# A change to a kernel

A Trainium2 kernel in raw Bass for eight cores. Each change is traced through the code before it is run; then its result is given, and at the end why.

## The inputs

From the reference program:

~~~python
kernel_name = 'mk_recurrent_d2_jaxref_1024_1cded3'
~~~

The reference program's inputs, by name, type and shape, before any split over the cores:

~~~text
L0_attn_x: float32 [8, 2048, 1024]
L0_attn_Wq: float32 [16, 64, 1024]
L0_attn_bq: float32 [16, 64]
L0_attn_Wk: float32 [16, 64, 1024]
L0_attn_bk: float32 [16, 64]
L0_attn_Wv: float32 [16, 64, 1024]
L0_attn_bv: float32 [16, 64]
L0_ffn_w_gate: float32 [2816, 1024]
L0_ffn_w_up: float32 [2816, 1024]
L0_ffn_w_down: float32 [1024, 2816]
L1_attn_norm_w: float32 [1024]
L1_attn_A_w: float32 [1024, 1024]
L1_attn_A_b: float32 [1024]
L1_attn_B_w: float32 [1024, 1024]
L1_attn_C_w: float32 [1024, 1024]
L1_attn_D_w: float32 [1024, 1024]
L1_attn_out_w: float32 [1024, 1024]
L1_attn_out_b: float32 [1024]
L1_ffn_norm_weight: float32 [1024]
L1_ffn_gate_w: float32 [8, 1024]
L1_ffn_w1: float32 [8, 2048, 1024]
L1_ffn_b1: float32 [8, 2048]
L1_ffn_w2: float32 [8, 1024, 2048]
L1_ffn_b2: float32 [8, 1024]
~~~

## The kernel

This version passes the check below. Parts that the changes do not touch are left out, as marked.

~~~python
import itertools
import numpy as np
import ml_dtypes
import concourse.bass as bass
import concourse.mybir as mybir
from concourse.bass_types import AP
from concourse.bass_utils import run_bass_kernel_spmd
F32 = mybir.dt.float32
BF16 = mybir.dt.bfloat16
I32 = mybir.dt.int32
I16 = mybir.dt.int16
AF = mybir.ActivationFunctionType
ALU = mybir.AluOpType
AX = mybir.AxisListType
B, S, D = 8, 2048, 1024
NT = S // 128
ND = D // 128
# ... lines 18 to 23 left out
KB = 1024
# ... lines 25 to 43 left out
        self.which = which
# ... lines 45 to 54 left out
def run_block(nc, sems, narrative):
    with nc.Block() as block:
        @block.sync
        def _(e):
            narrative(Prog("sync", e, sems))
        @block.gpsimd
        def _(e):
            narrative(Prog("gpsimd", e, sems))
        @block.tensor
        def _(e):
            narrative(Prog("tensor", e, sems))
        @block.vector
        def _(e):
            narrative(Prog("vector", e, sems))
        @block.scalar
        def _(e):
# ... lines 71 to 73 left out
SEM_NAMES = ["sx0", "sx1", "sw0", "sw1", "sw2", "sw3", "gw0", "gw1", "gw2",
             "gw3", "gpd", "sac", "sb2", "ted", "ved", "sed", "std0", "std1",
             "stx0", "stx1", "pod", "scs", "zfs", "lxc", "bvs", "xls", "sls",
             "wdl", "tls", "zls", "zst", "tst", "tris", "obrs"]
SEM_GROUPS = {"rings": 8, "wfs": 4, "ows": 2, "xts": 8, "xrs": 3, "b2s": 2, "oss": 2, "gas": 4,
              "fin": 4, "wqs": 10, "lxs": 5, "lxg": 4, "wls": 3, "wss": 2, "sos": 2, "wgs": 6,
              "x1l": 2, "x1w": 2}
SEM_NAMES += [f"{g}{i}" for g, n in SEM_GROUPS.items() for i in range(n)]
class _NSWrap:
# ... lines 83 to 85 left out
    def alloc_sbuf_tensor(self, name, shape, dtype, **kw):
        return self._nc.alloc_sbuf_tensor(self._pfx + name, shape, dtype, **kw)
# ... lines 88 to 100 left out
def done_by(inst, ctr, n=1):
    inst.then_inc(ctr.h, n)
    return (ctr, ctr.bump(n))
def after(eng, *tokens):
    for t in tokens:
        if t is not None:
            eng.wait_ge(t[0].h, t[1])
def make_consts(nc):
# ... lines 109 to 142 left out
    for n in ("rstd", "c0", "a1", "c1", "a2", "c2", "rq", "m1", "m2", "mx", "wt1", "wt2"):
# ... lines 144 to 150 left out
    const("ps2", [128, NT], I32)
    const("cnt", [128, 1], F32)
    const("cry", [128, 4], F32)
    const("flag", [128, 1], I32)
    return cs, cur[0]
CAP = 640
# ... lines 157 to 163 stand in the diff
    x_h = dram["x1"]
    w_h = dram["wabcd_t"]
    o_h = dram["out"]
    xs_h = dram["xs"]
    os_h = dram["os"]
    w1_h = dram["w1T"]
# ... lines 170 to 174 left out
    mv, bst, rstd, c0, a1, c1, a2, c2, rq = (cs[n] for n in (
        "mv", "bs1", "rstd", "c0", "a1", "c1", "a2", "c2", "rq"))
    nn, sq, rr, lg, pw, mneg = (cs[n] for n in ("nn", "sq", "rr", "lg", "pw", "mneg"))
    m1, m2, mx, wt1, wt2, ps1, ps2, cnt, flag = (cs[n] for n in (
        "m1", "m2", "mx", "wt1", "wt2", "ps1", "ps2", "cnt", "flag"))
    W8 = NT * NE
    def place(name, shape, dtype, off):
        return nc.alloc_sbuf_tensor_at(pfx + name, shape, dtype, offset=off)
    zTa = big
    hTa = big + 32 * KB
    ra = big + 64 * KB
    qa = big + 128 * KB
    assert qa + 64 * KB <= SBUF_END, qa + 64 * KB
    zT = place("zT", [128, NT * D], BF16, zTa)
    hT = place("hT", [128, ND * S], BF16, hTa)
    tall = place("tall", [128, NT * D], BF16, big + 132 * KB)
    ta, oh1, oh2, rk = (place(n, [128, W8], F32, qa + 64 * KB + 512 * i)
                        for i, n in enumerate(("ta", "oh1", "oh2", "rk")))
    msk = place("msk", [128, W8], BF16, qa + 66 * KB)
    obr = place("obr", [1, D], BF16, qa + 62 * KB)
    ring = [place(f"ring{i}", [128, 4096], BF16, ra + 8 * KB * (3, 4, 5, 6, 7, 0, 1, 2)[i])
            for i in range(8)]
    hTe = place("hTe", [128, 16 * CAP], BF16, qa)
    b2b = [place(f"b2b{i}", [128, D], F32, qa + (20 + 4 * i) * KB) for i in range(2)]
    ost = [place(f"ost{i}", [128, D], F32, qa + (28 + 4 * i) * KB) for i in range(2)]
    xTe = [place(f"xTe{i}", [128, ND * CAP], BF16, qa + (46 - 10 * i) * KB)
           for i in range(2)]
    xrow = [place(f"xrow{i}", [128, D], BF16, qa + (56 + 2 * i) * KB) for i in range(3)]
    def gate_set(tag, goff, woff, foff):
        gs = {}
        for k, n in enumerate("abcd"):
            gs[n] = [place(f"g{n}{tag}{i}", [128, 512], F32,
                           goff + (4 * k + 2 * i) * KB) for i in range(2)]
        gs["wb"] = [place(f"wb{tag}{i}", [128, 4 * D], BF16, o) for i, o in enumerate(woff)]
        gs["wf"] = [place(f"wf{tag}{i}", [128, D], F32, o) for i, o in enumerate(foff)]
        return gs
# ... lines 211 to 226 stand in the diff
        return AP(b.tensor, b.offset, [list(b.ap[0]), [1, n], [0, w]])
    def r3(t):
        return t[:].rearrange("p (t e) -> p t e", e=NE)
    def rc3(k):
        b = rcs[:]
        return AP(b.tensor, b.offset + k * NE, [list(b.ap[0]), [0, NT], [1, NE]])
# ... lines 233 to 235 left out
    def start(p, bank, fb_free, bufs, k_nw2, k_id, k_pw):
        V, A, T, G, Y = p.ve, p.se, p.te, p.gp, p.sy
# ... lines 238 to 241 left out
        k_tri = done_by(G.dma_start(out=tri[:], in_=dram["tri"].ap()), p.tris, 16)
# ... lines 243 to 245 left out
        k_gw = done_by(V.tensor_tensor(
            gws[:].rearrange("p (j e) -> p j e", e=NE),
            gwf[:].rearrange("p (j e) -> p j e", e=NE), b3(nw2a, ND, NE),
            ALU.mult), p.ved)
# ... lines 250 to 256 left out
        def norm(t, x_, k_x1, k_x1f):
# ... lines 258 to 265 left out
            V.tensor_scalar(mneg[:, 0:1], mean, -1.0, None, ALU.mult)
            V.tensor_scalar(rr[:, 0:1], var, 1e-5, None, ALU.add)
# ... lines 268 to 270 left out
            V.tensor_tensor(sq[:, 1:2], var, sq[:, 0:1], ALU.mult)
            V.drain()
            V.tensor_scalar(rr[:, 1:2], sq[:, 1:2], 1e-5, None, ALU.add)
            V.tensor_scalar(rr[:, 2:3], sq[:, 1:2], 1e-6, None, ALU.add)
            k = done_by(V.tensor_scalar(rr[:, 3:4], sq[:, 1:2], 1e-5, None, ALU.add), p.ved)
            after(G, k, k_pw)
            k = done_by(G.tensor_tensor(nn[:], rr[:], pw[:], ALU.pow), p.pod)
            yield
            after(A, k)
            def scaled(out, in_, by):
                return A.activation(out, in_, AF.Identity, scale=by)
            A.activation(rstd[:, col], nn[:, 0:1], AF.Identity, scale=1.0)
# ... lines 283 to 285 left out
            k = done_by(scaled(c0[:, col], mneg[:, 0:1], nn[:, 0:1]), p.sed)
            after(A, k)
            scaled(c1[:, col], c0[:, col], nn[:, 1:2])
            k = done_by(scaled(c2[:, col], c0[:, col], nn[:, 2:3]), p.sed)
            after(A, k, k_ztr.get(t - 1))
            k_z = done_by(A.activation(zb[:], x_[:], AF.Identity, bias=c1[:, col],
                                       scale=a1[:, col]), p.sed)
            after(A, k_t.get(t - 1))
            k_x1f[t] = done_by(A.activation(xr[:], x_[:], AF.Identity, bias=c2[:, col],
                                            scale=a2[:, col]), p.sed)
            after(G, k_x1f[t], k_tst.get(t - 1), k_nw2 if t == 0 else None)
            k_t[t] = done_by(G.tensor_tensor(tb[:], xr[:], nw2b[:], ALU.mult), p.pod)
# ... lines 298 to 300 left out
            yield
# ... lines 302 to 313 left out
            yield
# ... lines 315 to 322 left out
            fb_free[b] = k_lg[t] = done_by(V.tensor_scalar(
                lg[:, t * NE:(t + 1) * NE], pq[b][:, 0:NE], rq[:, col], None, ALU.mult),
                p.ved)
            yield
        ab_tok = {}
# ... lines 328 to 331 left out
        def load_abcd(nk, w, gs, *room):
            i = wf_n.get(id(gs), 0)
            wf_n[id(gs)] = i + 1
            sl = i % len(gs["wf"])
            after(Y, wf_free.get((id(gs), sl)), *room)
            k_wf[nk, w] = sl, done_by(Y.dma_start(out=gs["wf"][sl][:], in_=w_h.ap()[nk, w]),
                                      p.wfs[sl], 16)
        def cast_abcd(nk, w, gs, *room):
            wb = gs["wb"][nk % len(gs["wb"])]
            sl, k = k_wf[nk, w]
            after(V, k, ab_free.get(nk - len(gs["wb"])), *room)
            wf_free[id(gs), sl] = ab_tok[nk, w] = done_by(V.tensor_tensor(
                wb[:, w * D:(w + 1) * D].rearrange("p (j n) -> p j n", j=ND),
                gs["wf"][sl][:].rearrange("p (j n) -> p j n", j=ND), b3(nwa, ND, 128),
                ALU.mult), p.ved)
        k_bank = {}
# ... lines 348 to 353 stand in the diff
            after(Y, k_zst[4 * c + 3], k_zst[4 * c + 2], *room)
# ... lines 355 to 366 stand in the diff
                    inst = T.matmul(bank[:], wb[:, w * D + j * 128: w * D + (j + 1) * 128],
                                    strided_ap(zT, ch * 4 * D + j * 128,
# ... lines 369 to 386 stand in the diff
                    else:
                        inst = A.activation(g_[:], bank[:], AF.Sigmoid)
# ... lines 389 to 395 stand in the diff
                    V.drain()
                    if nk < K0:
                        V.tensor_copy(cry[:, nk:nk + 1], carry[nk])
# ... lines 399 to 408 stand in the diff
        def load_piece():
            k = piece_next[0]
            if k >= 8 * NE:
                return
            piece_next[0] += 1
            e, i = k // 8, k % 8
            if k >= 8:
                after(G, piece_free[k - 8])
# ... lines 417 to 425 left out
                    [:, 4 * q:4 * q + 4, :]
            piece_tok[k] = done_by(G.dma_start(out=d_, in_=s_), sem, 16)
        l1 = L1()
        l1.norm = norm
        l1.k_bank = k_bank
        l1.load_z = load_z
# ... lines 432 to 439 stand in the diff
            after(Y, k_dn, k_lg[last], k_t[last], k_zst[last], k_zst[last - 1],
                  k_xst[last], k_xst[last - 1])
            for c in range(4):
                after(Y, k_tst[4 * c + 3])
                k_tl[c] = done_by(Y.dma_start(
                    out=tall[:, c * 4 * D:(c + 1) * 4 * D].rearrange("p (t d) -> p t d", t=4),
                    in_=dram["trow"].ap()[c * 512:(c + 1) * 512, :]
                    .rearrange("(t p) d -> p t d", p=128)), p.xts[4 + c], 16)
            after(G, k_dn)
            k_cast = done_by(G.dma_start(out=obr[:], in_=dram["outb_row"].ap()), p.obrs, 16)
            def top(src, one, best):
# ... lines 451 to 454 left out
                V.tensor_tensor(r3(rk), r3(rk), rc3(0), ALU.mult)
# ... lines 456 to 460 left out
            after(V, k_lg[last])
            top(lg, oh1, m1)
            V.scalar_tensor_tensor(ta[:], oh1[:], -1e30, lg[:], ALU.mult, ALU.add)
            V.drain()
            top(ta, oh2, m2)
            k_m = done_by(V.tensor_tensor(msk[:], oh1[:], oh2[:], ALU.add), p.ved)
# ... lines 467 to 475 stand in the diff
                                start=False, stop=(s == NT - 1))
            done_by(inst, p.ted)
            ctp = pq[6]
            for tc in range(NT):
                inst = T.matmul(ctp[:, 0:NE], ones[:], msk[:, tc * NE:(tc + 1) * NE],
                                start=(tc == 0), stop=(tc == NT - 1))
            k_rk = done_by(inst, p.ted)
            after(V, k_rk)
            V.tensor_scalar(ta[:], rkp[:, 0:W8], float(CAP), 1e6, ALU.is_ge, ALU.mult)
            V.tensor_tensor(r3(rk), rkp[:, 0:W8].rearrange("p (t e) -> p t e", e=NE),
                            rc3(1), ALU.add)
            V.tensor_reduce(cnt[:], ctp[:, 0:NE], axis=AX.X, op=ALU.max)
            V.drain()
            V.tensor_tensor(rk[:], rk[:], ta[:], ALU.add)
            V.tensor_scalar(flag[:], cnt[:], float(CAP), None, ALU.is_gt)
            V.drain()
            V.tensor_tensor(oh1[:], oh1[:], rk[:], ALU.mult)
            V.tensor_tensor(oh2[:], oh2[:], rk[:], ALU.mult)
            V.drain()
            V.tensor_reduce(m1[:], r3(oh1), axis=AX.X, op=ALU.add)
            V.tensor_reduce(m2[:], r3(oh2), axis=AX.X, op=ALU.add)
            V.drain()
            V.tensor_copy(ps1[:], m1[:])
            k_pos = done_by(V.tensor_copy(ps2[:], m2[:]), p.ved)
            last_slot = G.to_reg(SLOTS - 1)
            after(G, k_pos, k_fill)
            for tc in range(NT):
                after(G, k_tl[tc // 4])
                for ps in (ps1, ps2):
                    k_sc = done_by(G.indirect_dma_start(
# ... lines 506 to 513 stand in the diff
            V.tensor_scalar(wt1[:], wt2[:], 1.0, None, ALU.add)
            V.drain()
# ... lines 516 to 522 stand in the diff
            n_row = [0]
            blocks = [(e, blk) for e in range(NE) for blk in range(NBLK)]
            k_row = {}
            def load_rows():
                k = n_row[0]
                if k == len(blocks):
# ... lines 529 to 549 stand in the diff
            k_b2 = {}
            b2_free = {}
            def load_b2(e):
                after(Y, b2_free.get(e - 2), k_sc if e < 2 else None)
                k_b2[e] = done_by(Y.dma_start(
                    out=b2b[e % 2][:],
                    in_=b2_h.ap()[:, e * D:(e + 1) * D].partition_broadcast(128)),
# ... lines 557 to 566 stand in the diff
            k_mm2 = {}
            k_o = {}
            ost_n = [0]
            for e in range(NE):
                load_b2(e)
                if e == NE - 1:
                    k_room = xrow_free[(NE * NBLK - 1) % 3]
                    for w in (3, 1, 0, 2):
                        load_abcd(K0, w, g2nd, k_room)
                    for w in (3, 1, 0, 2):
                        cast_abcd(K0, w, g2nd, k_room)
                after(T, k_xT[e])
                for hc in range(16):
# ... lines 580 to 582 left out
                    after(T, k_bank.get(b), k_bank.get(b + 1))
# ... lines 584 to 591 left out
                    k_mm = done_by(inst, p.ted)
                    if hc % 4 == 3:
                        piece_free[e * 8 + hc // 4] = k_mm
                        load_piece()
                    after(A, k_mm, k_sc if e == 0 and hc == 0 else None)
                    k_bank[b] = k_bank[b + 1] = k_h[e] = done_by(A.activation(
                        hTe[:, hc * CAP:(hc + 1) * CAP].rearrange("p (n c) -> p n c", n=2),
                        two_banks(b), AF.Gelu, bias=b1s[:, e * 16 + hc: e * 16 + hc + 1]),
# ... lines 600 to 603 left out
                for blk in range(NBLK):
                    o_ = ost[ost_n[0] % 2]
                    k_o_free = k_o.get(ost_n[0] - 2)
                    for half in range(2):
                        b = 4 + (blk % 2) * 2 + half
                        after(T, k_mm2.get(b))
                        for hc in range(16):
                            inst = T.matmul(
                                pq[b][:],
                                hTe[:, hc * CAP + blk * 128: hc * CAP + (blk + 1) * 128],
                                ring[4 + hc // 4][:, (hc % 4) * D + half * 512:
                                                  (hc % 4) * D + (half + 1) * 512],
                                start=(hc == 0), stop=(hc == 15))
                        k_mm = done_by(inst, p.ted)
                        after(V, k_mm, k_b2[e])
                        if half == 0:
                            after(V, k_o_free, k_sc if e == 0 and blk == 0 else None)
                        k_mm2[b] = done_by(V.tensor_tensor(
                            o_[:, half * 512:(half + 1) * 512], pq[b][:],
                            b2b[e % 2][:, half * 512:(half + 1) * 512], ALU.add), p.ved)
                    s0 = e * CAP + blk * 128
                    after(Y, k_mm2[b])
# ... lines 626 to 628 left out
                    if e + 1 < NE:
                        turn_rows(e + 1, blk)
                        load_rows()
                b2_free[e] = k_mm2[b]
                for q in range(4):
                    piece_free[e * 8 + 4 + q] = k_mm
                for q in range(4):
                    load_piece()
# ... lines 637 to 687 stand in the diff
                k_ow[i] = done_by(G.dma_start(
# ... lines 689 to 700 stand in the diff
                if nk == ND - 2:
                    load_ow(0, ab_free[nk])
                    load_ow(1, ab_tok[ND - 1, 2])
            k_ab = ab_free[ND - 1]
            k_ps = {}
# ... lines 706 to 712 stand in the diff
                    k_x2[tc] = done_by(Y.dma_start(
                        out=xt2[tc % 4][:], in_=x_h.ap()[tc * 128:(tc + 1) * 128, :]),
                        p.xts[tc % 4], 16)
            for tc in range(3):
                load_x(tc)
# ... lines 718 to 730 stand in the diff
                        inst = T.matmul(pq[b][:], hT[:, j * S + tc * 128: j * S + (tc + 1) * 128],
                                        owT[j // 4][:, (j % 4) * D + half * 512: (j % 4) * D + (half + 1) * 512],
                                        start=False, stop=(j == ND - 1))
                    k_y = done_by(inst, p.ted)
                    after(V, k_y, k_n)
                    o_ = ot[r][:, half * 512:(half + 1) * 512]
                    k_ps[b] = done_by(V.tensor_tensor(o_, pq[b][:], o_, ALU.add), p.ved)
                V.drain()
                after(V, k_gy[tc])
                k_m = done_by(V.tensor_tensor(ot[r][:], ot[r][:], gy[:, tc * D:(tc + 1) * D],
                                              ALU.mult), p.ved)
                after(G, k_m, k_x2[tc])
                k_x2f[tc] = done_by(G.tensor_tensor(ot[r][:], ot[r][:], xt2[r][:], ALU.add),
                                    p.pod)
                after(Y, k_x2f[tc])
                k_st[tc] = done_by(Y.dma_start(out=o_h.ap()[tc * 128:(tc + 1) * 128, :],
                                               in_=ot[r][:]), p.fin[r], 16)
            after(Y, *(k_st[NT - 4 + i] for i in range(4)))
            return flag
        l1.rest = rest
# ... lines 751 to 753 left out
def make_l0(nc, dram, pq, psum, cs, big, make_l1_, pfx="a_"):
    x_h = dram["x"]
# ... lines 756 to 759 left out
    def place(name, shape, dtype, off):
        return nc.alloc_sbuf_tensor_at(pfx + name, shape, dtype, offset=off)
# ... lines 762 to 765 left out
    w_at = big
# ... lines 767 to 808 left out
    def narrative(p):
        V, A, T, G, Y = p.ve, p.se, p.te, p.gp, p.sy
        for t, h in ((ident, "ident"), (negm, "negm")):
            k_id = done_by(G.dma_start(out=t[:], in_=dram[h].ap()), p.gpd, 16)
# ... lines 813 to 817 left out
        for i, (n, g, col, w) in enumerate(pieces):
            k_w[n, g] = done_by(G.dma_start(
# ... lines 820 to 822 left out
            if (n, g) == ("v", 0):
                k_bv = done_by(G.dma_start(
# ... lines 825 to 830 left out
        def load_x(i):
# ... lines 832 to 834 left out
            k_ld[i] = done_by(Y.dma_start(out=(xf + [xt2])[n][:],
                                          in_=x_h.ap()[i * 128:(i + 1) * 128, :]), p.lxs[n], 16)
# ... lines 837 to 847 left out
        def bn(i):
# ... lines 849 to 856 left out
            k = done_by(V.tensor_scalar(ve0[:, i:i + 1], mv0[:, 2 * i + 1:2 * i + 2], 1e-5,
                                        None, ALU.add), p.ved)
            after(G, k, k_pw)
            k = done_by(G.tensor_tensor(rs0[:, i:i + 1], ve0[:, i:i + 1], pw[:, 0:1],
                                        ALU.pow), p.pod)
            yield
            after(V, k)
            k_st[i] = done_by(V.scalar_tensor_tensor(
                nm0[:, i:i + 1], mv0[:, 2 * i:2 * i + 1], -1.0, rs0[:, i:i + 1],
                ALU.mult, ALU.mult), p.ved)
# ... lines 867 to 882 left out
        def norm_tile(i):
            buf = (xf + [xt2])[x_buf(i)]
            after(A, k_ld[i], k_st[i], k_tr.get(i - 2))
            k_xf[i] = done_by(A.activation(xnb[i % 2][:], buf[:], AF.Identity,
                                           bias=nm0[:, i:i + 1], scale=rs0[:, i:i + 1]),
                              p.sed)
        def turn_tile(i):
# ... lines 890 to 892 left out
            assert c < 2 or all(tag in done for tag, _ in chunk_tasks(c - 2))
            after(T, k_xf[i], k_id if i == 0 else None)
            for j in range(ND):
                inst = T.transpose(bk[:, j * 128:(j + 1) * 128],
                                   xnb[i % 2][:, j * 128:(j + 1) * 128], ident[:])
                if j == 3:
                    yield
# ... lines 900 to 904 left out
            yield
        def qk_group(which, c, hp):
# ... lines 907 to 910 left out
            for j in range(ND):
# ... lines 912 to 915 left out
                if j % 2 == 1 and j < ND - 1:
                    yield
# ... lines 918 to 920 left out
            if which == "q":
                after(A, qk_last.get(c - 2))
                fb_free[b] = k_q[c, hp] = done_by(A.activation(
                    dst[:, hp * 512:(hp + 1) * 512], pq[b], AF.Identity,
                    bias=bqs[:, hp:hp + 1], scale=0.125), p.sed)
            else:
                fb_free[b] = k_k[c, hp] = done_by(A.activation(
                    dst[:, hp * S + c * 512: hp * S + (c + 1) * 512], pq[b], AF.Identity,
                    bias=bks[:, hp:hp + 1], scale=1.0), p.sed)
            yield
# ... lines 931 to 980 left out
        k_row = {}
# ... lines 982 to 1028 left out
        def x_norm(t):
            after(A, k_ld[t])
            k_xf[t] = done_by(A.activation(qb[2][:, 0:D], qb[2][:, 0:D], AF.Identity,
                                           bias=nm0[:, t:t + 1], scale=rs0[:, t:t + 1]), p.sed)
# ... lines 1033 to 1042 left out
        def load_unit(u):
            if u < len(units):
                src, w, _ = units[u]
# ... lines 1046 to 1049 left out
        def turn_unit(u, k):
            _, w, dst = units[u]
# ... lines 1052 to 1071 left out
        def quant_units():
            load_unit(0)
            load_unit(1)
            k_m = {}
# ... lines 1076 to 1123 left out
        gs = [bn(i) for i in range(4)]
# ... lines 1125 to 1315 left out
        l1 = new_l1(p, bank, fb_free, dict(zb=zb, zTt=zTt, tb=tb, xr=xr, nw2b=nw2b), k_nw2, k_id, k_pw)
# ... lines 1317 to 1320 left out
        k_hT = {}
        k_dn = {}
# ... lines 1323 to 1328 left out
        k_gs = {}
        k_xst = {}
        k_sbf = {}
        def x_turn(t):
# ... lines 1333 to 1340 left out
            fb_free[b] = k_xqT[t] = done_by(A.activation(xqT[t % 2][:], bk, AF.Identity,
                                                         scale=1.0), p.sed)
        def gate_up(t, s):
# ... lines 1344 to 1348 left out
            for half in range(2):
                after(T, k_h.get((half, s % 2)))
                for j in range(ND):
                    inst = T.matmul(pq[b + half][:, 0:w], xqT[t % 2][:, j * 128:(j + 1) * 128],
                                    strided_ap(wg, (2 * i0 + half) * D + j * 128,
# ... lines 1354 to 1356 left out
                if half == 0:
# ... lines 1358 to 1364 left out
            k_h[1, s % 2] = k_g[hf] = done_by(V.tensor_tensor(d_, pq[b + 1][:, 0:w], d_,
                                                              ALU.mult), p.ved)
        def h_turn(t, hf):
# ... lines 1368 to 1370 left out
            for c0, n in ((11 * hf, 8), (11 * hf + 8, 3)):
                b = bank()
                bk = pq[b].bitcast(BF16)
                for c in range(n):
                    o0 = (c0 + c - 11 * hf) * 128
# ... lines 1376 to 1378 left out
                after(A, k, k_dn.get(t - 1))
                fb_free[b] = k_hT[t] = done_by(A.activation(
                    hqT[:, c0 * 128:(c0 + n) * 128], bk[:, 0:n * 128], AF.Identity, scale=1.0),
                    p.sed)
        def tail_loads(t):
# ... lines 1384 to 1388 left out
            after(Y, k_x1f.get(t - 2), k_xst.get(t - 2))
            k_x1l[t] = done_by(Y.dma_start(out=x1t[t % 2][:],
                                           in_=x_h.ap()[t * 128:(t + 1) * 128, :]),
                               p.x1l[t % 2], 16)
        def down(t, half):
            after(T, k_hT[t], k_wd if t == 0 else None, k_gs.get(t - 1))
            for c in range(NI):
                inst = T.matmul(pq[4 + half], hqT[:, c * 128:(c + 1) * 128],
                                strided_ap(wd, half * 4 * FFN_I + c * 128,
                                           [[FFN_I, 4], [1, 128]]),
                                start=(c == 0), stop=(c == NI - 1))
            k_dn[t] = done_by(inst, p.ted)
        def gate_silu(t):
            after(A, k_dn[t], k_sg.get(t - 1))
            k_gs[t] = done_by(A.activation(gb[:], psum[:, 2048:3072], AF.Silu), p.sed)
        def residual(t):
            after(V, k_gs[t], k_sl[t])
            k_sbf[t] = k = done_by(V.tensor_tensor(gb[:], gb[:], sb[:], ALU.mult), p.ved)
            after(G, k, k_x1l[t])
            k_sg[t] = k_x1[t] = done_by(G.tensor_tensor(x1t[t % 2][:], x1t[t % 2][:], gb[:],
                                                        ALU.add), p.pod)
        def x1_store(t):
            after(Y, k_x1[t])
            k_xst[t] = done_by(Y.dma_start(out=x1_h.ap()[t * 128:(t + 1) * 128, :],
                                           in_=x1t[t % 2][:]), p.x1w[t % 2], 16)
        k_zero = done_by(G.memset(zt[:], 0.0), p.pod)
# ... lines 1415 to 1428 left out
        k_fill = None
        for t in range(NT):
            prev, more, done_, last_ = t > 0, t + 1 < NT, t > 1, t == NT - 1
            nrm = l1.norm(t - 2, x1t[t % 2], k_x1, k_x1f) if done_ else iter(())
            if done_:
                gate_silu(t - 2)
# ... lines 1435 to 1468 left out
            k_fill = zero_piece(t - 2) or k_fill
            next(nrm, None)
# ... lines 1471 to 1477 left out
            next(nrm, None)
# ... lines 1479 to 1487 left out
            next(nrm, None)
# ... lines 1489 to 1491 left out
            next(nrm, None)
            k_c[1] = quant_c(k, 1, HW)
        l1.k_bank.update({0: k_h[0, 0], 1: k_h[1, 0], 2: k_h[0, 1], 3: k_h[1, 1]})
        t = NT - 1
        gate_silu(t - 1)
# ... lines 1497 to 1505 left out
        l1.group(0, 0)
        nrm = l1.norm(t - 1, x1t[(t - 1) % 2], k_x1, k_x1f)
        next(nrm)
# ... lines 1509 to 1514 left out
        next(nrm)
        next(nrm)
        down(t, 1)
        next(nrm)
        gate_silu(t)
        residual(t)
        after(G, k_dn[t])
        for i in range(3):
            l1.load_piece()
        x1_store(t)
        l1.cast_w(1, 0)
        l1.cast_w(1, 2)
        l1.load_w(2, 3)
        l1.load_w(2, 1)
# ... lines 1529 to 1545 stand in the diff
    p.ve.bn_stats(stt[:, 6:12], xtile[:, 512:1024])
    p.ve.drain()
    p.ve.bn_aggr(stt[:, 12:14], stt[:, 0:12])
    p.ve.drain()
    p.ve.tensor_scalar(stt[:, 14:15], stt[:, 13:14], eps, None, ALU.add) \
        .then_inc(p.ved.h, 1)
# ... lines 1552 to 1558 left out
    p.ve.scalar_tensor_tensor(stt[:, 12:13], stt[:, 12:13], -1.0,
                              stt[:, 15:16], ALU.mult, ALU.mult) \
# ... lines 1561 to 1563 left out
    inst = p.se.activation(xn_out, xtile, AF.Identity,
                           bias=stt[:, 12:13], scale=stt[:, 15:16])
    if out2 is not None:
        inst = p.se.activation(out2, xtile, AF.Identity,
                               bias=stt[:, 12:13], scale=stt[:, 15:16])
    return inst
def make_l1_attn(nc, dram, pq, pfx="c_"):
    x_h = dram["x1"]
# ... lines 1572 to 1587 left out
    owT = nc.alloc_sbuf_tensor("owT", [128, ND * D], BF16)
# ... lines 1589 to 1592 left out
    obr = nc.alloc_sbuf_tensor("obr", [1, D], BF16)
# ... lines 1594 to 1603 left out
    def narrative(p):
# ... lines 1605 to 1612 left out
        for j in range(ND):
            p.gp.dma_start(out=owT[:, j * D:(j + 1) * D],
# ... lines 1615 to 1623 left out
        for (dst, row) in ((nwb, nwr), (obb, obr)):
            for vh in range(2):
# ... lines 1626 to 1633 left out
                p.se.activation(dst[:, vh * 512:(vh + 1) * 512], bank[:],
                                AF.Identity, scale=1.0).then_inc(p.sed.h, 1)
                se_bc.append(p.sed.bump())
# ... lines 1637 to 1644 left out
        for i in range(NT):
# ... lines 1646 to 1649 left out
            p.sy.dma_start(out=xt[sl][:], in_=x_h.ap()[i * 128:(i + 1) * 128, :]) \
# ... lines 1651 to 1657 left out
            se_xn.append(p.sed.bump())
# ... lines 1659 to 1667 left out
            p.ve.tensor_scalar(stt[:, 1:2], stt[:, 0:1], 1.0 / D, 1e-5,
                               ALU.mult, ALU.add).then_inc(p.ved.h, 1)
# ... lines 1670 to 1680 left out
            p.ve.tensor_tensor(tmp[:], xn1t[sl][:], nwb[:], ALU.mult) \
# ... lines 1682 to 1684 left out
            p.se.activation(xn2b[sl][:], tmp[:], AF.Identity,
                            scale=stt[:, 2:3]).then_inc(p.sed.h, 1)
# ... lines 1687 to 1689 left out
            ve_x2.append(p.ved.v)
# ... lines 1691 to 1699 left out
            te_tr.append(p.ted.bump())
# ... lines 1701 to 1704 left out
            ve_evac.append(p.ved.bump())
# ... lines 1706 to 1712 left out
        for nk in range(ND):
# ... lines 1714 to 1726 left out
            for w in range(4):
                for ch in range(4):
                    bank = pq[(w * 4 + ch) % 2]
                    if not (nk == 0 and w == 0 and ch < 2):
                        p.te.wait_ge(p.sed.h, se_ev[(w * 4 + ch - 2) % 100]
                                     if False else se_gprev2)
                    for j in range(ND):
                        inst = p.te.matmul(
                            bank[:],
                            wsl[sl][:, (w * ND + j) * 128:(w * ND + j + 1) * 128],
                            xn2T[:, j * S + ch * 512: j * S + (ch + 1) * 512],
# ... lines 1738 to 1741 left out
                    if w == 0:
                        p.se.wait_ge(p.ved.h, ve_dbprev) if ve_dbprev else None
                        p.se.activation(ga[:, ch * 512:(ch + 1) * 512], bank[:],
                                        AF.Sigmoid, bias=ab_sb[:, nk:nk + 1]) \
                            .then_inc(p.sed.h, 1)
                    elif w == 1:
                        p.se.activation(gb_[:, ch * 512:(ch + 1) * 512], bank[:],
                                        AF.Identity, scale=1.0).then_inc(p.sed.h, 1)
                    elif w == 2:
                        p.se.activation(gc[:, ch * 512:(ch + 1) * 512], bank[:],
                                        AF.Sigmoid).then_inc(p.sed.h, 1)
                    else:
                        p.se.activation(gd[:, ch * 512:(ch + 1) * 512], bank[:],
                                        AF.Sigmoid).then_inc(p.sed.h, 1)
# ... lines 1756 to 1765 left out
            p.ve.tensor_tensor(hT[:, nk * S:(nk + 1) * S], gc[:], hs_[:],
                               ALU.mult).then_inc(p.ved.h, 1)
# ... lines 1768 to 1771 left out
        for tc in range(NT):
            sl = tc % 2
            b0 = pq[2 + (tc % 2) * 2]
# ... lines 1775 to 1821 left out
def make_l1_ffn(nc, dram, pq, pfx="d_"):
    x_h = dram["x1"]
# ... lines 1824 to 1860 left out
    def narrative(p):
# ... lines 1862 to 1880 left out
        for vh in range(2):
# ... lines 1882 to 1887 left out
            p.se.activation(nwb[:, vh * 512:(vh + 1) * 512], bank[:],
                            AF.Identity, scale=1.0).then_inc(p.sed.h, 1)
# ... lines 1890 to 1895 left out
        for i in range(NT):
# ... lines 1897 to 1912 left out
            p.ve.tensor_scalar(stt[:, 1:2], stt[:, 0:1], 1.0 / D, 1e-6,
                               ALU.mult, ALU.add).then_inc(p.ved.h, 1)
# ... lines 1915 to 1929 left out
            p.se.activation(tb[sl][:], tmp[:], AF.Identity,
                            scale=stt[:, 2:3]).then_inc(p.sed.h, 1)
# ... lines 1932 to 1951 left out
        for tc in range(NT):
# ... lines 1953 to 1964 left out
            p.se.activation(gl[:, tc * NE:(tc + 1) * NE], bank[:, 0:NE],
                            AF.Identity, scale=1.0).then_inc(p.sed.h, 1)
# ... lines 1967 to 1969 left out
        for tc in range(NT):
# ... lines 1971 to 1986 left out
            p.se.activation(gsc[:, 4:12], g8, AF.Exp, bias=gsc[:, 2:3]) \
# ... lines 1988 to 1990 left out
            p.ve.tensor_tensor(c8, c8, gsc[:, 4:12], ALU.mult)
            p.ve.drain()
            p.ve.tensor_reduce(gsc[:, 12:13], c8, axis=AX.X, op=ALU.add)
# ... lines 1994 to 1996 left out
            p.ve.tensor_scalar(c8, c8, gsc[:, 12:13], None, ALU.mult) \
# ... lines 1998 to 2006 left out
        for e in range(NE):
# ... lines 2008 to 2014 left out
            for q in range(4):
# ... lines 2016 to 2025 left out
                w1qv.append((sq, sq.bump(16)))
# ... lines 2027 to 2035 left out
            for vh in range(2):
# ... lines 2037 to 2041 left out
                p.se.activation(b2b[:, vh * 512:(vh + 1) * 512], bank[:],
                                AF.Identity, scale=1.0).then_inc(p.sed.h, 1)
                se_b2prev = p.sed.bump()
            for hf in range(4):
# ... lines 2046 to 2048 left out
                for hc in range(NHC2):
# ... lines 2050 to 2067 left out
                    p.se.activation(
                        hTh[:, hc * 512:(hc + 1) * 512],
                        bank[:], AF.Gelu, bias=b1s[:, e * 16 + hc: e * 16 + hc + 1]) \
# ... lines 2071 to 2076 left out
                for tr in range(4):
                    tc = hf * 4 + tr
                    for dh in range(2):
# ... lines 2080 to 2100 left out
                        p.ve.scalar_tensor_tensor(a_sl, bank[:], ce, a_sl,
                                                  ALU.mult, ALU.add)
                        p.ve.drain()
                        p.ve.scalar_tensor_tensor(
                            a_sl, b2b[:, dh * 512:(dh + 1) * 512], ce, a_sl,
                            ALU.mult, ALU.add).then_inc(p.ved.h, 1)
# ... lines 2107 to 2116 left out
        for tc in range(NT):
# ... lines 2118 to 2123 left out
            p.sy.dma_start(out=xt[sl][:], in_=x_h.ap()[tc * 128:(tc + 1) * 128, :]) \
# ... lines 2125 to 2144 left out
            p.ve.tensor_tensor(otb[sl][:], s1b[sl][:], tdst, ALU.mult)
            p.ve.drain()
            p.ve.tensor_tensor(otb[sl][:], xt[sl][:], otb[sl][:], ALU.add) \
# ... lines 2148 to 2173 left out
def build_fused():
# ... lines 2175 to 2186 left out
    base = nc.sbuf_base
    narrC = make_l1_attn(nc, dram, pq)
    nc.sbuf_base = base
    narrD = make_l1_ffn(nc, dram, pq)
    nc.sbuf_base = base
    cs, big = make_consts(nc)
# ... lines 2193 to 2200 stand in the diff
            phase_barrier(p)
            narrD(p)
    run_block(nc, sems, narrative)
    return nc
def _prep_inputs(inputs):
    x = np.ascontiguousarray(np.asarray(inputs["L0_attn_x"], dtype=np.float32))
# ... lines 2207 to 2278 left out
~~~

## The check

Each version is built for the chip and then run in the instruction-level simulator with its race detector on. The run must end, and the outputs must be finite and agree with the reference within bounds. A version can fail by a data race, a semaphore race, a deadlock, NaN or inf, wrong values, a read of memory that it has not written, or a refusal by the build. The simulator fills memory that was never written with NaN and refuses most reads of bytes that still belong to an earlier tile.

## Change 1, to the kernel above

~~~diff
--- before.py
+++ after.py
@@ -157,7 +157,7 @@
 NBLK = CAP // 128
 SLOTS = NE * CAP
 HALF = CAP // 2
-K0 = 3
+K0 = 4
 class L1:
     pass
 def make_l1(nc, dram, pq, cs, big, spare, pfx="e_"):
@@ -211,16 +211,18 @@
     cry = cs["cry"]
     fin = qa + 68352
     assert fin + 8 * KB <= SBUF_END
-    g1st = gate_set("p", hTa + 12 * KB, [big + (60 + 8 * i) * KB for i in range(K0)],
+    g1st = gate_set("p", hTa + 12 * KB, [big + (60 + 8 * i) * KB for i in range(3)],
                     (spare, hTa + 8 * KB, big + 84 * KB))
-    g2nd = gate_set("q", qa, (qa + 36 * KB, qa + 46 * KB),
+    g2nd = gate_set("q", qa, (qa + 46 * KB, qa + 36 * KB),
                     (qa + 54 * KB, qa + 58 * KB, fin, fin + 4 * KB))
+    ga3 = [place(f"ga3{i}", [128, 512], F32, fin + 2 * i * KB) for i in range(2)]
+    sg = place("sg", [128, D], F32, qa + 32 * KB)
     gy = place("gy", [128, NT * D], F32, ra)
     gb0 = [place(f"gb0{i}", [128, D], F32, qa + (16 + 8 * i) * KB) for i in range(2)]
     gb1 = [place(f"gb1{i}", [128, D], F32, qa + (20 + 8 * i) * KB) for i in range(2)]
     xt2 = [place(f"xt2{i}", [128, D], F32, zTa + i * 4 * KB) for i in range(4)]
     ot = [place(f"ot{i}", [128, D], F32, zTa + (16 + i * 4) * KB) for i in range(4)]
-    owT = [place(f"owT{i}", [128, ND * D // 2], BF16, qa + (36 + 18 * i) * KB)
+    owT = [place(f"owT{i}", [128, ND * D // 2], BF16, qa + (46 + 8 * i) * KB)
            for i in range(2)]
     def b3(t, n, w):
         b = t[:]
@@ -348,6 +350,7 @@
         k_g = {n: {} for n in "abcd"}
         n_ch = [0]
         k_hT = {}
+        k_hs = {}
         k_zl = {}
         carry = {}
         def load_z(c, *room):
@@ -355,12 +358,13 @@
             k_zl[c] = done_by(Y.dma_start(out=zT[:, c * 4 * D:(c + 1) * 4 * D],
                                           in_=dram["z_img"].ap()[:, c * 4 * D:(c + 1) * 4 * D]),
                               p.xts[c], 16)
-        def group(nk, ch, gs):
+        def group(nk, ch, gs, *room):
             wb = gs["wb"][nk % len(gs["wb"])]
             r = n_ch[0] % 2
             n_ch[0] += 1
+            b0 = 4 * r if nk >= K0 else 0
             for n, w in (("d", 3), ("b", 1), ("a", 0), ("c", 2)):
-                b = "dbac".index(n)
+                b = b0 + "dbac".index(n)
                 bank = pq[b]
                 after(T, k_bank.get(b), ab_tok[nk, w], k_zl[ch])
                 for j in range(ND):
@@ -369,18 +373,19 @@
                                                [[D, 4], [1, 128]]),
                                     start=(j == 0), stop=(j == ND - 1))
                 k_mm = done_by(inst, p.ted)
-                g_ = gs[n][r]
+                g_ = ga3[r] if (n, nk) == ("a", 3) else gs[n][r]
                 if n == "b":
                     after(V, k_mm, k_g["d"][r])
                     k_bank[b] = k_g["b"][r] = done_by(V.tensor_tensor(
                         g_[:], bank[:], gs["d"][r][:], ALU.mult), p.ved)
                     V.drain()
+                    yield
                     continue
                 if n == "d":
                     after(A, k_mm, k_g["b"].get(r))
                     inst = A.activation(g_[:], bank[:], AF.Sigmoid)
                 else:
-                    after(A, k_mm, k_hT.get(r))
+                    after(A, k_mm, k_hT.get(r), *room)
                     if n == "a":
                         inst = A.activation(g_[:], bank[:], AF.Sigmoid,
                                             bias=abs_[:, nk:nk + 1])
@@ -389,7 +394,7 @@
                 k_bank[b] = k_g[n][r] = done_by(inst, p.sed)
                 if n == "a":
                     after(V, k_g["a"][r])
-                    V.tensor_tensor_scan(gs["b"][r][:], gs["a"][r][:], gs["b"][r][:],
+                    V.tensor_tensor_scan(gs["b"][r][:], g_[:], gs["b"][r][:],
                                          zcol[:] if ch == 0 else carry[nk],
                                          ALU.mult, ALU.add)
                     carry[nk] = gs["b"][r][:, 511:512]
@@ -399,10 +404,14 @@
                         carry[nk] = cry[:, nk:nk + 1]
                 elif n == "c":
                     after(V, k_g["c"][r])
-                    k_hT[r] = done_by(V.tensor_tensor(
+                    k_hT[r] = k_hs[nk, ch] = done_by(V.tensor_tensor(
                         hT[:, nk * S + ch * 512: nk * S + (ch + 1) * 512],
                         gs["c"][r][:], gs["b"][r][:], ALU.mult), p.ved)
+                yield
             ab_free[nk] = k_mm
+        def whole(*a):
+            for _ in group(*a):
+                pass
         piece_tok = {}
         piece_free = {}
         piece_next = [0]
@@ -432,8 +441,9 @@
         l1.load_piece = load_piece
         l1.load_w = lambda nk, w, *room: load_abcd(nk, w, g1st, *room)
         l1.cast_w = lambda nk, w, *room: cast_abcd(nk, w, g1st, *room)
-        l1.group = lambda nk, ch: group(nk, ch, g1st)
-        def rest(k_dn, k_xst, k_fill):
+        l1.group = lambda nk, ch: whole(nk, ch, g1st)
+        l1.parts = lambda nk, ch: group(nk, ch, g1st)
+        def rest(k_dn, k_gs, k_xst, k_fill):
             last = NT - 1
             load_z(3)
             k_tl = {}
@@ -467,9 +477,11 @@
             k_wt = done_by(V.tensor_tensor(wt2[:], m2[:], m1[:], ALU.subtract), p.ved)
             for w in (0, 2):
                 cast_abcd(2, w, g1st)
-            group(1, 0, g1st)
+            for w in (3, 1, 0):
+                load_abcd(3, w, g1st)
+            whole(1, 1, g1st)
             rkp = pq[7]
-            after(T, k_m, k_tri)
+            after(T, k_m, k_tri, k_gs)
             T.matmul(rkp[:, 0:W8], tri[:], msk[:], start=True, stop=False)
             for s in range(1, NT):
                 inst = T.matmul(rkp[:, s * NE:W8], ones[:], msk[:, 0:W8 - s * NE],
@@ -506,8 +518,15 @@
                         out=xs_h.ap(), out_offset=bass.IndirectOffsetOnAxis(ps[:, tc:tc + 1], 0),
                         in_=tall[:, tc * D:(tc + 1) * D], in_offset=None,
                         bounds_check=last_slot, oob_is_err=False), p.scs, 16)
-            for nk, ch in ((1, 1), (1, 2), (0, 3), (1, 3), (2, 0), (2, 1), (2, 2), (2, 3)):
-                group(nk, ch, g1st)
+            for nk, ch in ((1, 2), (0, 3), (1, 3)):
+                whole(nk, ch, g1st)
+            for w in (3, 1):
+                cast_abcd(3, w, g1st)
+            load_abcd(3, 2, g1st)
+            whole(2, 0, g1st)
+            for w in (0, 2):
+                cast_abcd(3, w, g1st)
+            whole(2, 1, g1st)
             after(A, k_wt)
             k_ex = done_by(A.activation(wt2[:], wt2[:], AF.Exp), p.sed)
             after(V, k_ex)
@@ -516,7 +535,6 @@
             V.reciprocal(wt1[:], wt1[:])
             V.drain()
             V.tensor_tensor(wt2[:], wt2[:], wt1[:], ALU.mult)
-            k_first = k_hT[(n_ch[0] - 1) % 2]
             xrow_free = {}
             k_xT = {}
             bank_tr = {}
@@ -529,21 +547,21 @@
                     return
                 n_row[0] += 1
                 e, blk = blocks[k]
-                after(Y, xrow_free.get(k % 3), k_sc if k < 3 else None)
+                after(Y, xrow_free.get(k % 3), *((k_sc, ab_tok[3, 2]) if k < 3 else ()))
                 s0 = e * CAP + blk * 128
                 k_row[k] = done_by(Y.dma_start(
                     out=xrow[k % 3][:], in_=xs_h.ap()[s0:s0 + 128, :]), p.xrs[k % 3], 16)
             def turn_rows(e, blk):
                 k = e * NBLK + blk
                 row = xrow[k % 3]
-                b = blk % 4
+                b = blk % 4 + (4 if e == 0 else 0)
                 bank = pq[b][:].bitcast(BF16)
-                after(T, k_row[k], k_bank.get(b))
+                after(T, k_row[k], k_bank.get(b), k_pos if k == 0 else None)
                 for j in range(ND):
                     inst = T.transpose(bank[:, j * 128:(j + 1) * 128],
                                        row[:, j * 128:(j + 1) * 128], ident[:])
                 k_tt = xrow_free[k % 3] = done_by(inst, p.ted)
-                after(A, k_tt, k_first if k == 0 else None)
+                after(A, k_tt, ab_tok[3, 2] if k == 0 else None)
                 k_bank[b] = k_xT[e] = done_by(A.activation(
                     strided_ap(xTe[e % 2], blk * 128, [[CAP, ND], [1, 128]]),
                     bank.rearrange("p (j c) -> p j c", j=ND), AF.Identity, scale=1.0), p.sed)
@@ -557,10 +575,26 @@
                     p.b2s[e % 2], 16)
             for blk in range(3):
                 load_rows()
-            for blk in range(NBLK):
-                turn_rows(0, blk)
-                load_rows()
-            after(G, k_first)
+            for nk, ch in ((2, 2), (2, 3), (3, 0), (3, 1)):
+                whole(nk, ch, g1st, k_dn, k_fill)
+            whole(3, 2, g1st)
+            turn_rows(0, 0)
+            load_rows()
+            turn_rows(0, 1)
+            load_rows()
+            last_g = group(3, 3, g1st)
+            next(last_g)
+            next(last_g)
+            turn_rows(0, 2)
+            load_rows()
+            next(last_g)
+            turn_rows(0, 3)
+            load_rows()
+            for _ in last_g:
+                pass
+            turn_rows(0, 4)
+            load_rows()
+            after(G, k_hs[3, 3])
             for i in range(3):
                 load_piece()
             k_h = {}
@@ -637,51 +671,63 @@
             k_moe = k_mm
             k_oall = [k_o[ost_n[0] - 2], k_o[ost_n[0] - 1]]
             k_gy = {}
-            gb_free = {}
             k_xg = {}
+            k_xn = {}
+            k_in = {}
+            k_mix = {}
+            def load_gate_x(tc):
+                if tc < NT:
+                    after(Y, k_moe if tc == 0 else None)
+                    k_xg[tc] = done_by(Y.dma_start(
+                        out=gy[:, tc * D:(tc + 1) * D],
+                        in_=x_h.ap()[tc * 128:(tc + 1) * 128, :]), p.xts[tc % 8], 16)
             def gather_pair(tc):
+                if tc >= NT:
+                    return
                 r = tc % 2
-                after(Y, k_moe if tc == 0 else None)
-                k_xg[tc] = done_by(Y.dma_start(
-                    out=gy[:, tc * D:(tc + 1) * D], in_=x_h.ap()[tc * 128:(tc + 1) * 128, :]),
-                    p.xts[tc % 8], 16)
                 after(G, *(k_oall if tc == 0 else ()))
-                after(G, gb_free.get(tc - 2))
-                ks = []
+                after(G, k_mix.get(tc - 2))
+                k_in[tc] = []
                 for n, (ps, buf) in enumerate(((ps1, gb0), (ps2, gb1))):
-                    ks.append(done_by(G.indirect_dma_start(
+                    k_in[tc].append(done_by(G.indirect_dma_start(
                         out=buf[r][:], out_offset=None, in_=os_h.ap(),
                         in_offset=bass.IndirectOffsetOnAxis(ps[:, tc:tc + 1], 0),
                         bounds_check=last_slot, oob_is_err=False), p.gas[2 * r + n], 16))
-                return ks
-            def gate_tile(tc, ks):
+            def gate_norm(tc):
+                g_ = gy[:, tc * D:(tc + 1) * D]
+                after(A, k_xg[tc])
+                k_xn[tc] = done_by(A.activation(g_, g_, AF.Identity, bias=c0[:, tc:tc + 1],
+                                                scale=rstd[:, tc:tc + 1]), p.sed)
+            def gate_mix(tc):
                 r = tc % 2
                 g_ = gy[:, tc * D:(tc + 1) * D]
-                after(A, k_xg[tc])
-                k = done_by(A.activation(g_, g_, AF.Identity, bias=c0[:, tc:tc + 1],
-                                         scale=rstd[:, tc:tc + 1]), p.sed)
-                after(V, k, *ks)
+                after(V, k_xn[tc], *k_in[tc])
                 V.scalar_tensor_tensor(g_, gb0[r][:], wt1[:, tc:tc + 1], g_,
                                        ALU.mult, ALU.add)
                 V.drain()
-                k = done_by(V.scalar_tensor_tensor(g_, gb1[r][:], wt2[:, tc:tc + 1], g_,
-                                                   ALU.mult, ALU.add), p.ved)
-                after(A, k)
-                k = done_by(A.activation(gb1[r][:], g_, AF.Sigmoid), p.sed)
+                k_mix[tc] = done_by(V.scalar_tensor_tensor(
+                    g_, gb1[r][:], wt2[:, tc:tc + 1], g_, ALU.mult, ALU.add), p.ved)
+            def gate_silu(tc):
+                g_ = gy[:, tc * D:(tc + 1) * D]
+                after(A, k_mix[tc], k_gy.get(tc - 1))
+                k = done_by(A.activation(sg[:], g_, AF.Sigmoid), p.sed)
                 after(G, k)
-                k_gy[tc] = gb_free[tc] = done_by(G.tensor_tensor(g_, g_, gb1[r][:], ALU.mult),
-                                                 p.pod)
-            k_pair = {}
+                k_gy[tc] = done_by(G.tensor_tensor(g_, g_, sg[:], ALU.mult), p.pod)
             for tc in range(2):
-                k_pair[tc] = gather_pair(tc)
+                load_gate_x(tc)
+                gather_pair(tc)
             seen = [0]
             def gate_step():
+                tc = seen[0]
                 seen[0] += 1
-                tc = seen[0] - 3
-                if 0 <= tc < NT:
-                    gate_tile(tc, k_pair[tc])
-                    if tc + 2 < NT:
-                        k_pair[tc + 2] = gather_pair(tc + 2)
+                load_gate_x(tc + 2)
+                if 0 <= tc - 3 < NT:
+                    gate_silu(tc - 3)
+                if 0 <= tc - 2 < NT:
+                    gate_mix(tc - 2)
+                    gather_pair(tc)
+                if tc < NT:
+                    gate_norm(tc)
             k_ow = {}
             def load_ow(i, k):
                 after(G, k)
@@ -689,12 +735,13 @@
                     out=owT[i][:].rearrange("p (j n) -> p j n", j=4),
                     in_=dram["outwT"].ap()[i * 512:(i + 1) * 512, :]
                     .rearrange("(j p) n -> p j n", p=128)), p.ows[i], 16)
+            k_bank.update(k_mm2)
             for nk in range(K0, ND):
                 order_ = (3, 1, 0, 2) if nk + 1 < ND else ()
                 for w in order_:
                     load_abcd(nk + 1, w, g2nd)
                 for ch in range(4):
-                    group(nk, ch, g2nd)
+                    whole(nk, ch, g2nd)
                     if order_:
                         cast_abcd(nk + 1, order_[ch], g2nd)
                     gate_step()
@@ -706,7 +753,7 @@
             k_x2 = {}
             k_x2f = {}
             k_st = {}
-            after(T, k_ow[0], k_ow[1], k_hT[0], k_hT[1], k_cast)
+            after(T, k_ow[0], k_ow[1], k_cast)
             def load_x(tc):
                 if tc < NT:
                     after(Y, k_ab if tc == 0 else None, k_x2f.get(tc - 4))
@@ -718,13 +765,17 @@
             for tc in range(NT):
                 r = tc % 4
                 load_x(tc + 3)
+                if tc < 3:
+                    gate_step()
+                if tc % 4 == 0:
+                    after(T, k_hs[ND - 1, tc // 4])
                 after(A, k_x2[tc], k_st.get(tc - 4), k_ab if tc == 0 else None)
                 k_n = done_by(A.activation(ot[r][:], xt2[r][:], AF.Identity,
                                            bias=c0[:, tc:tc + 1], scale=rstd[:, tc:tc + 1]),
                               p.sed)
                 for half in range(2):
-                    b = 4 + (tc % 2) * 2 + half
-                    after(T, k_ps.get(b), k_mm2.get(b))
+                    b = (tc % 2) * 2 + half
+                    after(T, k_ps.get(b), k_bank.get(b))
                     T.matmul(pq[b][:], ones[0:1, :], obr[:, half * 512:(half + 1) * 512],
                              start=True, stop=False)
                     for j in range(ND):
@@ -1529,17 +1580,28 @@
         l1.group(0, 1)
         nrm = l1.norm(t, x1t[t % 2], k_x1, k_x1f)
         next(nrm)
+        g = l1.parts(0, 2)
+        next(g)
+        next(g)
+        next(nrm)
+        next(g)
+        next(g)
+        next(g, None)
         l1.cast_w(2, 3)
         l1.cast_w(2, 1)
         l1.load_w(2, 0)
         l1.load_w(2, 2)
-        l1.group(0, 2)
+        g = l1.parts(1, 0)
+        next(g)
+        next(g)
         next(nrm)
-        next(nrm)
+        next(g)
+        next(g)
+        next(g, None)
         next(nrm)
         for i in range(2):
             l1.load_piece()
-        return l1, k_dn[NT - 1], k_xst, k_fill
+        return l1, k_dn[NT - 1], k_gs[NT - 1], k_xst, k_fill
     return narrative
 def _emit_layernorm(p, xn_out, xtile, stt, eps=1e-5, out2=None):
     p.ve.bn_stats(stt[:, 0:6], xtile[:, 0:512])
@@ -2193,8 +2255,8 @@
     layer0 = make_l0(nc, dram, pq, psum, cs, big,
                      lambda spare: make_l1(nc, dram, pq, cs, big, spare))
     def narrative(p):
-        l1, k_dn, k_xst, k_fill = layer0(p)
-        over = l1.rest(k_dn, k_xst, k_fill)
+        l1, k_dn, k_gs, k_xst, k_fill = layer0(p)
+        over = l1.rest(k_dn, k_gs, k_xst, k_fill)
         with p.eng.If(p.eng.value_load(over[0:1, 0:1])):
             phase_barrier(p)
             narrC(p)
~~~

### Trace

**Step 1. Hunks.**
- `K0 = 4`: one more `nk` runs with `g1st`.
- Places: `g1st` keeps three `wb`; `g2nd` swaps its `wb` pair; new `ga3` (at `fin`) and `sg` (qa+32K); `owT` at qa+46K and qa+54K.
- `group` becomes a generator with `*room`, `k_hs`, bank base `b0 = 4 * r` for `nk >= K0`, and `ga3` for gate a of `nk` 3.
- `rest`: `k_gs` added; loads and casts of `nk` 3; group order changed; `turn_rows(0, ..)` on banks 4-7; `k_first` removed.
- Gate tail split into `load_gate_x`, `gather_pair`, `gate_norm`, `gate_mix`, `gate_silu`; semaphores `xts`, `gas`.
- `k_bank.update(k_mm2)`; output matmuls on banks 0-3, `k_hs` waits, three extra `gate_step` calls.
- Layer 0: `parts` interleaved with `norm`; `k_gs` returned.

**Step 2. Does hT of `nk` 3 overwrite live gates?** Relative to `big`, hT starts at 32K with 4K per `nk`, so `nk` 3 takes 44-48K. That is `g1st` gate a, slots 0 and 1. `g_ = ga3[r] if (n, nk) == ("a", 3)` moves gate a away. The last reads of the old slots are the scans of (2,2) and (2,3), earlier on the same Vector queue as the hT writes and each followed by `V.drain()`. `nk` 2 takes 40-44K, which is `wf` slot 1. Taking the twelve earlier loads as indices 0-11, those for `nk` 3 are 12, 13, 14, 15: slots 0, 1, 2, 0. Slot 1 (w=1) is cast before `whole(2, 0)` on Vector, and that group's `V.drain()` calls stand between the cast and the hT write, so the hT write comes after. `wb[0]` needs `ab_free[0]`, set by (0,3) before `cast_abcd(3, 3)`. Closed.

**Step 3. ga3 at `fin`.** Bytes qa+68352 to qa+72448; `msk` ends at qa+67840. Activation waits `k_dn, k_fill` in (2,2) through (3,1), before the first write. Reuse at (3,2) waits `k_hT.get(r)`, which follows the scan. `cry` has 4 columns, for `nk` 0-3. What layer 0 keeps at these bytes is in omitted lines; nothing printed conflicts.

**Step 4. Rings 5-7 (64-88K) over `wb` and `wf`.** `after(G, k_hs[3, 3])` follows the last matmul reading `wb[0]` and all casts. This closes it.

**Step 5. PSUM.** `turn_rows(0, 0)` writes bank 4; banks 4 and 5 were read by the silu, and `after(T, k_m, k_tri, k_gs)` comes earlier on TensorE. Banks 6 and 7 (`ctp`, `rkp`) were read by Vector before `k_pos`, waited at k == 0. Block 4 returns to bank 4 with `k_bank`. The down matmuls of e=0 are reached after `k_xT[0]`, the last evacuation. Sixteen groups have run before (4,0), so r = 0: banks 0-3, then 4-7 at (4,1), guarded by the updated `k_bank`. The output matmuls wait `k_bank.get(b)`. No conflict shows.

**Step 6. Late SBUF.** `wb` for `nk` 4 is index 0, qa+46-54K, the `xTe[0]` bytes; e=7 reads `xTe[1]` (36-46K), and `k_room` is a TensorE token after e=6's first-layer matmuls. `owT0` overwrites `nk` 6's `wb` after `ab_free[6]`; `owT1` overwrites `wf` slots 0 and 1 after `ab_tok[7, 2]`, the last cast. `sg` is `ost[1]`: silu 0 waits mix 0, which waits gathers issued after `k_oall`. Reuse waits `k_gy.get(tc - 1)`. These hold.

**Step 7. Gate steps.** The loop gives 4 × 4 = 16 steps (0-15), the tail three more (16-18). Step s loads x tile s+2, runs silu s-3, mix s-2, gather s, norm s. Silu therefore covers 0-15. `gather_pair` waits `k_mix.get(tc - 2)`, so its buffers and `gas` semaphores are free. Counts agree.

**Step 8. Are the `xts` semaphores free on reuse?** `load_gate_x` increments `p.xts[tc % 8]` by 16, and its only wait is `k_moe if tc == 0`. Tile m and tile m+8 share a semaphore. The Trainium skill's DMA page says DMAs from one issuer do not complete in order, and that two in flight on one semaphore can satisfy a wait early. So Sync must be known to run after tile m has landed before it issues m+8. Only `gate_norm(m)` on Activation waits for tile m.

Sync's remaining waits in this loop are in `load_abcd(nk + 1, w, g2nd)`, on `wf_free`, a Vector cast token.
- `nk` 5: `load_abcd(6, 2)` waits cast (5,2), issued at `nk` 4, ch 3, before step 3. Group (4,3) on Vector awaits Activation tokens issued after norm 2. Tiles 0-2 are thus known landed. Loads in steps 4-7 are tiles 6-9; 8 and 9 need 0 and 1. Fine.
- `nk` 6: `load_abcd(7, 2)` waits cast (6,2), issued at `nk` 5, ch 3, after group (5,3) and before `gate_step` 7. That covers norms 0-6. Steps 8-11 load tiles 10-13, needing 2-5. Fine.
- `nk` 7: `order_` is `()`, so Sync waits on nothing. Steps 12 and 13 load tiles 14 and 15, needing 6 and 7.

Tile 6 is covered. Tile 7 is not: norm 7 is in step 7, after cast (6,2).

**Step 9. Could another Sync wait cover tile 7?** `load_ow` is on the GpSimd queue. `load_x(0)` waits `k_ab`, but is emitted after the loop. The other casts awaited, (6,3), (6,1), (6,0), are earlier still. So Sync may issue tile 15, on `xts[7]`, while tile 7 (issued at step 5, same semaphore) has not been shown complete; Activation's wait in `gate_norm(7)` can then be met by a mix of both DMAs' increments. In the earlier version, x tile m was issued at step m, with `nk` 3-7: tile 15 came at step 15, after the Sync waits at the start of `nk` 6 (step 12), which covered tile 7. The load two steps earlier and the loss of one `nk` round removed that cover.

**Step 10. Remaining places.** The tail `load_x(tc)` on `xts[0..3]` follows `k_ab`; the (7,3) matmuls come after Activation tokens later than norm 11, so tiles 8-11 have landed. `k_hs[ND - 1, tc // 4]` is in place before each quarter of the output matmuls. Scatter-dependent loads come after `k_sc`, with their producers earlier in program order, so no cycle of waits shows.

**Step 11. Weighing.** The data regions and banks close on printed waits. The one open ordering is `xts[7]` between x tiles 7 and 15. In likely timing tile 7 lands long before, so values would be right, but no chain of waits orders the second increment after the first wait. A race detector that follows ordering should report it. The forecast is a semaphore race.

Verdict before the run: it fails with a semaphore race (chance of passing: 22 in 100).

### Result

The version failed with a semaphore race.

~~~text
SemaphoreRace: SP (I-1171) increments semaphore 155:xts7 from 32 to 48 and is not ordered after Activation (I-37970)'s wait for it >= 32, which can be met by SP (I-1155) (incremented it to 32) and also by this update: on hardware the wait may pass after either.
~~~

## Trying a fix

Steps 8 and 9 found it: SP I-1171 is x tile 15 (xts7 from 32 to 48), I-1155 is tile 7, and Activation's wait for 32 is `gate_norm(7)`. Sync needs `k_xn.get(tc - 8)` before each reuse, which covers every tile pair.

~~~diff
--- before.py
+++ after.py
@@ -678,5 +678,5 @@
             def load_gate_x(tc):
                 if tc < NT:
-                    after(Y, k_moe if tc == 0 else None)
+                    after(Y, k_moe if tc == 0 else None, k_xn.get(tc - 8))
                     k_xg[tc] = done_by(Y.dma_start(
                         out=gy[:, tc * D:(tc + 1) * D],
~~~

Norm 7 waits for tile 7 before it signals, so the increment to 48 becomes ordered after the wait for 32. Each awaited norm is emitted six steps before the load that waits for it, so no cycle of waits arises, and no bytes or counts change. The tail loads on `xts[0..3]` already follow norms 8-11 through `k_ab`. The remaining risk is a second fault behind the first, chiefly in the left-out layer-0 lines or in the reused places. Chance of passing: 85 in 100.

The patched version passed the check.

The pass confirms that the new wait removes the reported race and that no second fault hid behind it in the check; the patched version was not run on a chip. The patch cures the fault. For tiles 8 to 14 its wait repeats an order that cast tokens already gave; only tile 15 gains one, giving up Sync's freedom to issue that load ahead of norm 7.

## Why change 1 failed

The simulator's message applies it; the skill's DMA page reports stale reads on trn2 when two DMAs in flight share a semaphore. Before the change, Sync's wait on cast (6,2) followed norm 7 at step 9. On a chip the order is equally missing, but Sync may issue tile 7 once cast (5,2) is done and tile 15 only once cast (6,2) is done, four groups later, so actual harm is unclear and was not run.

The trace in hindsight. The forecast was right, by the real cause. Steps 8 and 9 decided it, by listing Sync's waits round by round; their counts hold when recounted. Step 9 is wrong to name the earlier load as part of what removed the cover. With the round of `nk` 3 kept, a load at step 13 would still follow Sync's waits at step 12, so the lost round alone removed it.

The result settles the doubt about `xts[7]`. The patched version's pass also supports, for the simulator, the closings of steps 2 to 7 and 10. Step 3 left the bytes at `fin` during layer 0 to omitted lines. Step 11's "In likely timing tile 7 lands long before" is an estimate, not run.

To carry over. When DMA loads rotate over a fixed set of semaphores and their order or the waits around them change, check for each reuse that the new load is ordered after the consumer's wait for the previous load, or after that load's own completion, especially in the last round where other waits drop out.
